# Weight preparation spread into the first sequence's attention phase, with the start-up loads reordered

A Trainium2 kernel in raw Bass, reviewed for correctness before it was run.

## The reference

~~~python
import numpy as np
import jax
import jax.numpy as jnp
def _softmax(x, axis=-1):
    return jax.nn.softmax(x, axis=axis)
def _gelu(x):
    return jax.nn.gelu(x, approximate=True)
def _silu(x):
    return jax.nn.silu(x)
def _sigmoid(x):
    return jax.nn.sigmoid(x)
def _layernorm(x, axis=-1, eps=1e-05):
    m = jnp.mean(x, axis=axis, keepdims=True)
    v = jnp.var(x, axis=axis, keepdims=True)
    return (x - m) / jnp.sqrt(v + eps)
def _scatter_add(tgt, idx, src, axis=0):
    return tgt.at[idx].add(src)
def _segment_sum(src, seg, n):
    return jax.ops.segment_sum(src, seg, n)
kernel_name = 'mk_hybrid_d1_jaxref_r4_a2e620'
def setup_inputs(seed: int=0):
    np.random.seed(seed)
    _w = jnp.asarray
    def _L0_attn_a_setup():
        import jax, jax.numpy as jnp
        import numpy as np
        N_HEADS = 16
        EPS = 1e-06
        def _feature_map(x):
            return jax.nn.elu(x) + 1.0
        key = jax.random.key(seed)
        k1, k2, k3 = jax.random.split(key, 3)
        B, S, D = (1, 512, 256)
        x = jax.random.normal(k1, (B, S, D), dtype=jnp.float32)
        causal_mask = jnp.tril(jnp.ones((S, S), dtype=bool))[None, None]
        W_qkv = jax.random.normal(k2, (D, 3 * D), dtype=jnp.float32) / np.sqrt(D)
        W_out = jax.random.normal(k3, (D, D), dtype=jnp.float32) / np.sqrt(D)
        return {'x': x, 'causal_mask': causal_mask, 'W_qkv': W_qkv, 'W_out': W_out}
    _L0_attn_a_in = _L0_attn_a_setup()
    def _L0_attn_b_setup():
        import jax, jax.numpy as jnp
        import numpy as np
        import math
        B, S, DIM = (2, 512, 256)
        H, KVH = (16, 4)
        HD = DIM // H
        WINDOW = 64
        ROPE_BASE = 10000.0
        EPS = 1e-06
        def _rms_norm(v):
            return v * jax.lax.rsqrt(jnp.mean(v * v, axis=-1, keepdims=True) + EPS)
        def _rope_tables(seqlen, dtype):
            inv_freq = 1.0 / ROPE_BASE ** (jnp.arange(0, HD, 2, dtype=jnp.float32) / HD)
            t = jnp.arange(seqlen, dtype=jnp.float32)
            freqs = jnp.outer(t, inv_freq)
            return (jnp.cos(freqs).astype(dtype)[None, None], jnp.sin(freqs).astype(dtype)[None, None])
        def _apply_rotary(v, cos, sin):
            half = v.shape[-1] // 2
            v1, v2 = (v[..., :half], v[..., half:])
            return jnp.concatenate((v1 * cos + v2 * sin, -v1 * sin + v2 * cos), axis=-1)
        key = jax.random.key(seed)
        ks = jax.random.split(key, 6)
        s = 0.02
        return {'x': jax.random.normal(ks[0], (B, S, DIM), jnp.float32), 'Wq': jax.random.normal(ks[1], (DIM, DIM), jnp.float32) * s, 'Wk': jax.random.normal(ks[2], (KVH * HD, DIM), jnp.float32) * s, 'Wv': jax.random.normal(ks[3], (KVH * HD, DIM), jnp.float32) * s, 'Wo': jax.random.normal(ks[4], (DIM, DIM), jnp.float32) * s, 'q_gain': jnp.ones((H,), jnp.float32), 'pair_mix': jnp.tile(jnp.eye(2, dtype=jnp.float32), (H // 2, 1, 1)) + 0.01 * jax.random.normal(ks[5], (H // 2, 2, 2), jnp.float32)}
    _L0_attn_b_in = _L0_attn_b_setup()
    def _L0_ffn_setup():
        import jax, jax.numpy as jnp
        import numpy as np
        EPS = 1e-05
        def _quantize(W):
            gamma = jnp.mean(jnp.abs(W))
            return jnp.clip(jnp.round(W / (gamma + EPS)), -1.0, 1.0)
        key = jax.random.key(seed)
        k_x, k_w1, k_b1, k_w2, k_b2 = jax.random.split(key, 5)
        n_embd = 256
        d_ff = 4 * n_embd
        B, S = (4, 1024)
        bound1 = 1.0 / np.sqrt(n_embd)
        bound2 = 1.0 / np.sqrt(d_ff)
        x = jax.random.normal(k_x, (B, S, n_embd), dtype=jnp.float32)
        W1 = jax.random.uniform(k_w1, (d_ff, n_embd), jnp.float32, -bound1, bound1)
        b1 = jax.random.uniform(k_b1, (d_ff,), jnp.float32, -bound1, bound1)
        W2 = jax.random.uniform(k_w2, (n_embd, d_ff), jnp.float32, -bound2, bound2)
        b2 = jax.random.uniform(k_b2, (n_embd,), jnp.float32, -bound2, bound2)
        return {'x': x, 'W1': W1, 'b1': b1, 'W2': W2, 'b2': b2}
    _L0_ffn_in = _L0_ffn_setup()
    _d = {'L0_attn_a_x': _L0_attn_a_in['x'], 'L0_attn_a_causal_mask': _L0_attn_a_in['causal_mask'], 'L0_attn_a_W_qkv': _L0_attn_a_in['W_qkv'], 'L0_attn_a_W_out': _L0_attn_a_in['W_out'], 'L0_attn_b_Wq': _L0_attn_b_in['Wq'], 'L0_attn_b_Wk': _L0_attn_b_in['Wk'], 'L0_attn_b_Wv': _L0_attn_b_in['Wv'], 'L0_attn_b_Wo': _L0_attn_b_in['Wo'], 'L0_attn_b_q_gain': _L0_attn_b_in['q_gain'], 'L0_attn_b_pair_mix': _L0_attn_b_in['pair_mix'], 'L0_ffn_W1': _L0_ffn_in['W1'], 'L0_ffn_b1': _L0_ffn_in['b1'], 'L0_ffn_W2': _L0_ffn_in['W2'], 'L0_ffn_b2': _L0_ffn_in['b2']}
    _x0 = _d['L0_attn_a_x']
    _d['L0_attn_a_x'] = jax.random.normal(jax.random.fold_in(jax.random.key(seed), 1), (32, 512, 256), dtype=_x0.dtype)
    del _x0
    return _d
def reference(L0_attn_a_x, L0_attn_a_causal_mask, L0_attn_a_W_qkv, L0_attn_a_W_out, L0_attn_b_Wq, L0_attn_b_Wk, L0_attn_b_Wv, L0_attn_b_Wo, L0_attn_b_q_gain, L0_attn_b_pair_mix, L0_ffn_W1, L0_ffn_b1, L0_ffn_W2, L0_ffn_b2):
    def _L0_attn_a_ref(x, causal_mask, W_qkv, W_out):
        import jax, jax.numpy as jnp
        import numpy as np
        N_HEADS = 16
        EPS = 1e-06
        def _feature_map(x):
            return jax.nn.elu(x) + 1.0
        B, S, D = x.shape
        H = N_HEADS
        hd = D // H
        qkv = x @ W_qkv
        q, k, v = jnp.split(qkv, 3, axis=-1)
        def to_heads(t):
            return t.reshape(B, S, H, hd).transpose(0, 2, 1, 3)
        q, k, v = (to_heads(q), to_heads(k), to_heads(v))
        phi_q = _feature_map(q)
        phi_k = _feature_map(k)
        k_cum = jnp.cumsum(phi_k, axis=2)
        kv = jnp.einsum('bhsi,bhsj->bhsij', phi_k, v)
        kv_cum = jnp.cumsum(kv, axis=2)
        numer = jnp.einsum('bhsi,bhsij->bhsj', phi_q, kv_cum)
        denom = jnp.einsum('bhsi,bhsi->bhs', phi_q, k_cum) + EPS
        attn_out = numer / denom[..., None]
        attn_out = attn_out.transpose(0, 2, 1, 3).reshape(B, S, D)
        return attn_out @ W_out
    def _L0_attn_b_ref(x, Wq, Wk, Wv, Wo, q_gain, pair_mix):
        import jax, jax.numpy as jnp
        import numpy as np
        import math
        B, S, DIM = (2, 512, 256)
        H, KVH = (16, 4)
        HD = DIM // H
        WINDOW = 64
        ROPE_BASE = 10000.0
        EPS = 1e-06
        def _rms_norm(v):
            return v * jax.lax.rsqrt(jnp.mean(v * v, axis=-1, keepdims=True) + EPS)
        def _rope_tables(seqlen, dtype):
            inv_freq = 1.0 / ROPE_BASE ** (jnp.arange(0, HD, 2, dtype=jnp.float32) / HD)
            t = jnp.arange(seqlen, dtype=jnp.float32)
            freqs = jnp.outer(t, inv_freq)
            return (jnp.cos(freqs).astype(dtype)[None, None], jnp.sin(freqs).astype(dtype)[None, None])
        def _apply_rotary(v, cos, sin):
            half = v.shape[-1] // 2
            v1, v2 = (v[..., :half], v[..., half:])
            return jnp.concatenate((v1 * cos + v2 * sin, -v1 * sin + v2 * cos), axis=-1)
        bsz, seqlen, dim = x.shape
        q = (x @ Wq.T).reshape(bsz, seqlen, H, HD).transpose(0, 2, 1, 3)
        k = (x @ Wk.T).reshape(bsz, seqlen, KVH, HD).transpose(0, 2, 1, 3)
        v = (x @ Wv.T).reshape(bsz, seqlen, KVH, HD).transpose(0, 2, 1, 3)
        q = _rms_norm(q)
        k = _rms_norm(k)
        cos, sin = _rope_tables(seqlen, q.dtype)
        q = _apply_rotary(q, cos, sin)
        k = _apply_rotary(k, cos, sin)
        q = q * q_gain.astype(q.dtype)[None, :, None, None]
        rep = H // KVH
        k_full = jnp.repeat(k, rep, axis=1)
        v_full = jnp.repeat(v, rep, axis=1)
        pos = jnp.arange(seqlen)
        mask = (pos[:, None] >= pos[None, :]) & (pos[:, None] - pos[None, :] < WINDOW)
        scale = 1.0 / math.sqrt(HD)
        scores = jnp.einsum('bhqd,bhkd->bhqk', q, k_full) * scale
        scores = jnp.where(mask[None, None], scores, jnp.finfo(scores.dtype).min)
        att = jax.nn.softmax(scores, axis=-1)
        y = jnp.einsum('bhqk,bhkd->bhqd', att, v_full)
        yp = y.reshape(bsz, H // 2, 2, seqlen, HD)
        y = jnp.einsum('bpitd,poi->bpotd', yp, pair_mix.astype(y.dtype)).reshape(bsz, H, seqlen, HD)
        out = y.transpose(0, 2, 1, 3).reshape(bsz, seqlen, dim) @ Wo.T
        return out
    def _L0_ffn_ref(x, W1, b1, W2, b2):
        import jax, jax.numpy as jnp
        import numpy as np
        EPS = 1e-05
        def _quantize(W):
            gamma = jnp.mean(jnp.abs(W))
            return jnp.clip(jnp.round(W / (gamma + EPS)), -1.0, 1.0)
        Wq1 = _quantize(W1)
        Wq2 = _quantize(W2)
        h = jax.nn.relu(jnp.einsum('bsd,fd->bsf', x, Wq1) + b1)
        out = jnp.einsum('bsf,df->bsd', h, Wq2) + b2
        return out
    x = L0_attn_a_x
    x = x + _L0_attn_a_ref(_layernorm(x, axis=-1), L0_attn_a_causal_mask, L0_attn_a_W_qkv, L0_attn_a_W_out)
    x = x + _L0_ffn_ref(_layernorm(x, axis=-1), L0_ffn_W1, L0_ffn_b1, L0_ffn_W2, L0_ffn_b2)
    x = x + _L0_attn_b_ref(_layernorm(x, axis=-1), L0_attn_b_Wq, L0_attn_b_Wk, L0_attn_b_Wv, L0_attn_b_Wo, L0_attn_b_q_gain, L0_attn_b_pair_mix)
    x = x + _L0_ffn_ref(_layernorm(x, axis=-1), L0_ffn_W1, L0_ffn_b1, L0_ffn_W2, L0_ffn_b2)
    return x
_drawn_inputs = setup_inputs
def setup_inputs(seed=0):
    import zlib
    import numpy as np
    out = dict(_drawn_inputs(seed))
    spreads = {'L0_attn_b_q_gain': (1.0, 0.6)}
    factors = {'L0_attn_b_Wq': 8.0,
     'L0_attn_b_Wk': 8.0,
     'L0_attn_b_Wv': 8.0,
     'L0_attn_b_Wo': 8.0,
     'L0_attn_b_pair_mix': 8.0,
     'L0_ffn_b1': 8.0,
     'L0_ffn_b2': 8.0}
    for name, (base, spread) in spreads.items():
        noise = np.random.default_rng([zlib.crc32(name.encode()), seed]).standard_normal(out[name].shape)
        drawn = base * np.exp(spread * noise) if base else spread * noise
        out[name] = jnp.asarray(drawn.astype(out[name].dtype))
    for name, factor in factors.items():
        out[name] = (out[name] * factor).astype(out[name].dtype)
    return out
~~~

## The kernel before

This version passed the check below.

Parts that the change does not touch are left out, as marked.

~~~python
from contextlib import ExitStack
import numpy as np
import concourse.bass as bass
from concourse import mybir
ALU = mybir.AluOpType
ACT = mybir.ActivationFunctionType
X = mybir.AxisListType.X
F32 = mybir.dt.float32
F32R = mybir.dt.float32r
BF16 = mybir.dt.bfloat16
P = 128
NSEQ, S, D = 32, 512, 256
NT = S // P
KB = D // P
H, HD = 16, 16
HB = H // KB
HV = HD + 1
VW = 2 * HD
FF = 4 * D
FB = FF // P
KVH = 4
REP = H // KVH
W = 64
NBL = S // W
QK = (H + KVH) * HD
NB = QK + KVH * HD
LN_EPS, A_EPS, RMS_EPS, Q_EPS = 1e-5, 1e-6, 1e-6, 1e-5
MASKED = -1e30
BR = 32
ROOT_SCALE = 0.375
UPS, DOWNS = 5, 4
ROOT_GUESS = 0x5F3759DF
SAFE_SCORE = 40.0
_WIDTHS = dict(ident=P, causal=P, heads=HB * HV, parity=2, qodd=P, qodd_rows=2 * P, qfirst_rows=2 * P, hot=2 * W,
# ... lines 35 to 39 left out
NCONST = _at
def constants():
# ... lines 42 to 52 left out
    put("qodd", np.where(np.tile(odd.T, (2, 1)), 0.0, MASKED))
# ... lines 54 to 66 left out
def build(nc, x, w_qkv, w_out, w_b, wo_b, gain, mix, w1, b1, w2, b2, const, out):
    with ExitStack() as ctx:
        def sb(name, shape, dt=F32):
            return ctx.enter_context(nc.sbuf_tensor(name, shape, dt))
        def sem(name):
            return ctx.enter_context(nc.semaphore(name))
        cst = sb("cst", [P, NCONST])
        C = {n: cst[:, a:b] for n, (a, b) in COL.items()}
# ... lines 75 to 154 left out
        Q = [ctx.enter_context(nc.psum_tensor(f"Q{n}", [P, S], F32)) for n in range(4)]
        HID = [ctx.enter_context(nc.psum_tensor(f"HID{n}", [P, S], F32)) for n in range(2)]
        Y = [ctx.enter_context(nc.psum_tensor(f"Y{n}", [P, S], F32)) for n in range(2)]
        st_a = a_s[:, 0].rearrange("p a n -> p (a n)")
        st_b = a_s[:, 1].rearrange("p a n -> p (a n)")
        st_wo, mixed = (st_b[:, n * 2 * D:(n + 1) * 2 * D].rearrange("p (o n) -> p o n", o=2) for n in range(2))
        st_wb = st_b[:, 4 * D:4 * D + KB * NB]
        st_ffn = ((x2[:].rearrange("p t d -> p (t d)"), x3[:].rearrange("p t d -> p (t d)")),
                  (ff.xn[:].rearrange("p t d -> p (t d)"), f_r[:].rearrange("p b n -> p (b n)")))
        gain_in, loaded_first, loaded, setup, rounded, abs_sums, setup_pe, thr_set, quantised, prepared, ones_set = (sem(n) for n in (
            "gain_loaded", "qkv_weights_loaded", "weights_loaded", "setup_steps", "weights_rounded", "abs_row_sums", "abs_sum_ready", "thresholds_ready",
            "quantise_steps", "weights_prepared", "constants_set"))
# ... lines 167 to 184 left out
        b_s = (b_s0, b_s1, b_s2, b_s3)
        AT_HID = (HID[0], HID[0])
        A_SCORES = B_SCORES = (Q[3], Q[0], Q[1], HID[1])
        ONE_HID, TWO_HID = (HID[0], HID[0]), (HID[0], HID[1])
        def turn_bank(t, j):
            return Q[3] if j and t == 0 else Q[2]
        QK_ORDER = (2, 3, 0, 1)
        def table(name, t, lo, hi):
            return C[name].rearrange("p (t d) -> p t d", t=NT)[:, t, lo:hi].unsqueeze(1).broadcast_to([P, H + KVH, hi - lo])
        block = ctx.enter_context(nc.Block())
        N_LOADS = 10
        N_PREPARED = 1
        class Step:
            def __init__(self, i):
                def there(j):
                    return j if not isinstance(j, int) or 0 <= j < NSEQ else None
                self.a, self.b, self.c, self.next_a = there(i), there(i - 1), there(i - 2), there(i + 1)
                self.last = isinstance(i, int) and i == NSEQ + 1
        def first_turn(s):
            return None if s is None else 0 if isinstance(s, int) and s == 0 else s * 2 - 1
        def second_turn(s):
            return None if s is None else 2 * NSEQ - 1 if isinstance(s, int) and s == NSEQ - 1 else s * 2 + 2
        def steps(engine, phase1, phase2):
            for i in (0, 1):
                phase1(Step(i))
                phase2(Step(i))
            with nc.Fori(2, NSEQ - 1, engines=[engine.engine], hint_back_edge=True) as i:
                phase1(Step(i))
                phase2(Step(i))
            for i in (NSEQ - 1, NSEQ):
                phase1(Step(i))
                phase2(Step(i))
            phase1(Step(NSEQ + 1))
        def both_ways(engine, program):
            engine.wait_ge(prepared, N_PREPARED)
            wide = engine.value_load(wide_i[0:1, 0:1], min_val=0, max_val=1)
            with engine.If(wide):
                program(True)
            with engine.Else():
                program(False)
        @block.sync
        def _(sp):
            sp.dma_start(gains[:, 0:H], gain.partition_broadcast(P)).then_inc(gain_in, 16)
            sp.dma_start(st_a[:, 0:KB * 3 * D].rearrange("p (k n) -> p k n", k=KB),
                         w_qkv.rearrange("(k p) n -> p k n", p=P)).then_inc(loaded_first, 16)
            sp.dma_start(cst[:], const).then_inc(loaded_first, 16)
            def load(a):
                if needed(a * NT):
                    sp.wait_ge(a_out, a * NT)
                src = x[a] if isinstance(a, int) else x[bass.ds(a, 1)].rearrange("o s d -> (o s) d")
                sp.dma_start(x0[:], src.rearrange("(t p) d -> p t d", p=P)).then_inc(x_in, 16)
            load(0)
            sp.wait_ge(x_in, 16)
            for half in range(KB):
                sp.dma_start(st_ffn[0][half], w1[half * P:(half + 1) * P]).then_inc(loaded, 16)
            for half in range(2):
                sp.dma_start(st_ffn[1][half].rearrange("p (k n) -> p k n", k=FB // 2),
                             w2[half * FF // 2:(half + 1) * FF // 2].rearrange("(k p) n -> p k n", p=P)).then_inc(loaded, 16)
            sp.dma_start(st_a[:, KB * 3 * D:KB * 4 * D].rearrange("p (k n) -> p k n", k=KB),
                         w_out.rearrange("(k p) n -> p k n", p=P)).then_inc(loaded, 16)
            sp.dma_start(st_wb.rearrange("p (k n) -> p k n", k=KB),
                         w_b.rearrange("(k p) n -> p k n", p=P)).then_inc(loaded, 16)
            sp.dma_start(st_wo, wo_b.rearrange("o p n -> p o n")).then_inc(loaded, 16)
            sp.dma_start(b1c[:], b1).then_inc(loaded, 16)
            sp.dma_start(b2f[:], b2.partition_broadcast(4 * BR)).then_inc(loaded, 16)
            sp.dma_start(mixc[:], mix).then_inc(loaded, 16)
            def store(c):
                sp.wait_ge(f_out, (second_turn(c) + 1) * 2)
                dst = out[c] if isinstance(c, int) else out[bass.ds(c, 1)].rearrange("o s d -> (o s) d")
                sp.dma_start(dst.rearrange("(t p) d -> p t d", p=P), x3[:]).then_inc(stored, 16)
            def phase1(s):
                if s.last:
                    store(s.c)
            def shift_v(b):
                sp.wait_ge(b_v_s, (b + 1) * NT)
                sp.dma_start(b_vm[0:W, 1:NT], b_v[W:P, 0:NT - 1]).then_inc(b_vm_s, 16)
                sp.dma_start(b_vm[W:P, 1:NT], b_v[0:W, 1:NT]).then_inc(b_vm_s, 16)
            def phase2(s):
                if s.b is not None:
# ... lines 264 to 266 left out
                if s.next_a is not None:
                    load(s.next_a)
            steps(sp, phase1, phase2)
            sp.wait_ge(stored, 16 * NSEQ)
        @block.tensor
        def _(pe):
            pe.wait_ge(ones_set, 5)
            def sum_rows():
                pe.wait_ge(abs_sums, 4)
                for half in range(2):
                    mm = pe.matmul(Y[0][:, 0:2], ones_f[:], gsum[:, half::2], start=(half == 0), stop=(half == 1))
                mm.then_inc(setup_pe, 1)
            def three(dst, lhs, rhs, n, start=True, last=True, loose=False):
                mm = None
                for k in range(n):
                    (lh, ll), (rh, rl) = lhs(k), rhs(k)
                    for j, (a, b) in enumerate(((lh, rh), (lh, rl), (ll, rh))):
                        mm = pe.matmul(dst, a, b, start=(start and k == 0 and j == 0), stop=(last and k == n - 1 and j == 2),
                                       skip_group_check=loose)
                return mm
# ... lines 287 to 397 left out
            def program(guarded):
                def phase1(s):
# ... lines 400 to 462 left out
                    def numer(ch, pair):
                        pe.wait_ge(a_sm, a * 16 + 4 * ch + 2 * pair + 2)
                        for r in (2 * pair, 2 * pair + 1):
                            cols = slice(r * P, (r + 1) * P)
                            for j in range(4):
                                k, e = divmod(j, 2)
                                mm = pe.matmul(Q[3][VW * j:VW * (j + 1), cols], a_v[:, ch, k * HB + 2 * r + e, :],
                                               a_s[:, ch % 2, r, j * P:(j + 1) * P],
                                               start=(r == 0), stop=True, skip_group_check=True)
                                if r == 3:
                                    mm.then_inc(a_o, 1)
                    def turn_numer(ch):
# ... lines 475 to 479 left out
                        if ch:
                            for k in range(KB):
                                pe.matmul(before[:, :, k, :, 0:HV], a_qT[:, k, ch * P:(ch + 1) * P],
                                          a_state[:, ch - 1, k].rearrange("p (r e) j -> p r e j", r=4),
                                          start=(k == 0), stop=False, skip_group_check=True)
                        pe.wait_ge(a_ne, a * NT + ch + 1)
                        for r in range(4):
                            mm = pe.matmul(Q[2][:, r * P:(r + 1) * P], a_nT[:, r], ident, is_transpose=True,
                                           start=(ch == 0 and r == 0), stop=True, skip_group_check=True)
                        mm.then_inc(a_nt, 1)
                    def turn_y(ch):
# ... lines 491 to 497 left out
                              lambda k: (wout_h[:, k, :], wout_l[:, k, :]), KB).then_inc(a_p, 1)
                    if a is None:
                        alone(own, carry, s.last)
                        if s.b is not None:
                            norm_for_b(s)
                            for t in range(NT):
                                qkv(s.b, t, NSEQ)
                        return
                    up(5)
                    qk(a, 2)
                    values(0)
                    down(4)
                    up(6)
                    down(5)
                    qk(a, 3)
                    up(7)
                    values(1)
                    turn_keys(0)
                    own_norm()
                    turn_keys(1)
                    down(6)
                    state(0)
                    scores(0)
                    up(0)
                    state(1)
                    down(7)
                    numer(0, 0)
                    state(2)
                    numer(0, 1)
                    up(1)
                    turn_numer(0)
                    scores(1)
                    up(2)
                    turn_y(0)
                    down(0)
                    project(0)
                    numer(1, 0)
# ... lines 535 to 729 left out
                    scores(3)
                    next_norm(1)
                    turn_numer(2)
                    down(2)
                    turn_y(2)
                    numer(3)
                    qk(s.next_a, 0, b)
                    project(2)
                    up(3)
                    turn_numer(3)
                    qk(s.next_a, 1, b)
                    turn_y(3)
                    up(4)
                    down(3)
                    project(3)
                norm_transpose(at, 0, Q)
                qk(0, 0)
                qk(0, 1)
                sum_rows()
                steps(pe, phase1, phase2)
            both_ways(pe, program)
        @block.scalar
        def _(act):
            def round_first():
                act.wait_ge(loaded_first, 32)
                act.activation(wqkv_h[:], st_a[:, 0:KB * 3 * D].rearrange("p (k n) -> p k n", k=KB), ACT.Copy).then_inc(rounded, 1)
            def round_rest():
                act.wait_ge(loaded, 16 * N_LOADS)
                act.activation(wout_h[:], st_a[:, KB * 3 * D:KB * 4 * D].rearrange("p (k n) -> p k n", k=KB), ACT.Copy).then_inc(rounded, 1)
                act.activation(wb_h[:], st_wb.rearrange("p (k n) -> p k n", k=KB), ACT.Copy).then_inc(rounded, 1)
                act.wait_ge(setup, 6)
                act.activation(wob_h[:], mixed, ACT.Copy).then_inc(rounded, 1)
            def norm_hi(n, turn, banks, halves=range(2)):
                for hf in halves:
                    act.wait_ge(n.turned, turn * 2 + hf + 1)
                    act.activation(n.xh[:, :, hf * D:(hf + 1) * D],
                                   banks[hf][:, :].rearrange("p (k n) -> p k n", k=KB), ACT.Copy).then_inc(n.hi, 1)
# ... lines 767 to 983 left out
                round_first()
                norm_hi(at, 0, Q)
                round_rest()
                steps(act, phase1, phase2)
            both_ways(act, program)
        @block.vector
        def _(dve):
            dve.wait_ge(gain_in, 16)
            dve.tensor_reduce(wide_f[:, 0:1], gains[:, 0:H], X, ALU.max, apply_absolute_value=True).then_inc(setup, 1)
            dve.wait_ge(setup, 1)
            dve.tensor_scalar(wide_f[:, 1:2], wide_f[:, 0:1], SAFE_SCORE / HD ** 0.5, None, ALU.is_le).then_inc(setup, 1)
            dve.wait_ge(setup, 2)
            dve.tensor_scalar(wide_i[:], wide_f[:, 1:2], -1.0, 1.0, ALU.mult, ALU.add).then_inc(prepared, 1)
            def prepare_first():
                dve.wait_ge(loaded_first, 32)
                dve.wait_ge(rounded, 1)
                dve.tensor_tensor(wqkv_l[:], st_a[:, 0:KB * 3 * D].rearrange("p (k n) -> p k n", k=KB), wqkv_h[:],
                                  ALU.subtract).then_inc(prepared, 1)
            def prepare_rest():
                dve.wait_ge(loaded, 16 * N_LOADS)
                for i in range(2):
                    dve.tensor_scalar(mixed[:, i, :], st_wo[:, 0, :], mixc[:, i:i + 1], None, ALU.mult).then_inc(setup, 1)
                dve.tensor_copy(b2r[:], b2f[:].unsqueeze(1).broadcast_to([4 * BR, 2, D])).then_inc(prepared, 1)
                dve.wait_ge(setup, 4)
                for i in range(2):
                    dve.scalar_tensor_tensor(out=mixed[:, i, :], in0=st_wo[:, 1, :], scalar=mixc[:, 2 + i:3 + i],
                                             in1=mixed[:, i, :], op0=ALU.mult, op1=ALU.add).then_inc(setup, 1)
                for j in range(2):
                    for half in range(2):
                        dve.tensor_reduce(gsum[:, 2 * j + half:2 * j + half + 1], st_ffn[j][half], X, ALU.add,
                                          apply_absolute_value=True).then_inc(abs_sums, 1)
                dve.wait_ge(rounded, 4)
                for hi, lo, src in ((wout_h, wout_l, st_a[:, KB * 3 * D:KB * 4 * D].rearrange("p (k n) -> p k n", k=KB)),
                                    (wb_h, wb_l, st_wb.rearrange("p (k n) -> p k n", k=KB)), (wob_h, wob_l, mixed)):
                    dve.tensor_tensor(lo[:], src, hi[:], ALU.subtract).then_inc(prepared, 1)
                dve.wait_ge(prepared, 6)
                for low in (slice(BR, 2 * BR), slice(3 * BR, 4 * BR)):
                    dve.tensor_tensor(b2r[low], b2f[low].unsqueeze(1).broadcast_to([BR, 2, D]), b2r[low], ALU.subtract).then_inc(prepared, 1)
                dve.wait_ge(setup_pe, 1)
                dve.tensor_scalar(thr[:, 0:2], Y[0][:, 0:2], 1.0 / (FF * D), Q_EPS, ALU.mult, ALU.add).then_inc(setup, 1)
                dve.wait_ge(setup, 7)
                dve.tensor_scalar(thr[:, 2:4], thr[:, 0:2], -0.5, None, ALU.mult).then_inc(setup, 1)
                dve.wait_ge(setup, 8)
                dve.tensor_scalar(thr[:, 0:2], thr[:, 0:2], 0.5, None, ALU.mult).then_inc(thr_set, 1)
                dve.wait_ge(ones_set, 5)
                dve.tensor_copy(ident_b[:], ident).then_inc(prepared, 1)
                dve.tensor_copy(ident_r[:], ident).then_inc(prepared, 1)
                dve.tensor_scalar(neg_ident[:], ident, -1.0, None, ALU.mult).then_inc(prepared, 1)
                dve.tensor_copy(qfirst_rows[:], C["qfirst_rows"].rearrange("p (m k) -> p m k", m=2)).then_inc(prepared, 1)
                dve.tensor_copy(qodd_rows[:], C["qodd_rows"].rearrange("p (m k) -> p m k", m=2)).then_inc(prepared, 1)
                dve.tensor_copy(hot[:], C["hot"].rearrange("p (m q) -> p m q", m=2)).then_inc(prepared, 1)
                dve.tensor_copy(qmask[:], C["qodd"]).then_inc(prepared, 1)
                dve.tensor_scalar(share[:], ones_f[0:4 * BR, :], 1.0 / BR, None, ALU.mult).then_inc(prepared, 1)
                dve.tensor_scalar(gains[:, 0:H], gains[:, 0:H], HD ** -0.5 * ROOT_SCALE, None, ALU.mult).then_inc(prepared, 1)
            def norm_stats(n, turn, src, tiles):
                if tiles[0] == 0 and needed(turn * NT):
                    dve.wait_ge(n.stats, turn * NT)
                    dve.wait_ge(n.ready, turn)
                    dve.wait_ge(n.normed, turn * NT)
                for t in tiles:
                    dve.bn_stats(n.st[:, t, :], src[:, t, :]).then_inc(n.bn, 1)
                for t in tiles:
                    dve.wait_ge(n.bn, turn * NT + t + 1)
                    dve.sem_inc(dve_gate)
                    dve.bn_aggr(n.mv[:, t, :], n.st[:, t, :]).then_inc(n.stats, 1)
            def norm_apply(n, turn, src):
# ... lines 1050 to 1052 left out
                for t in range(NT):
                    dve.tensor_scalar(n.xn[:, t, :], src[:, t, :], n.mv[:, t, 0:1], n.rstd[:, t:t + 1],
                                      ALU.subtract, ALU.mult).then_inc(n.normed, 1)
            def norm_lo(n, turn, banks, halves=range(2)):
                for hf in halves:
                    dve.wait_ge(n.hi, turn * 2 + hf + 1)
                    dve.tensor_tensor(n.xl[:, :, hf * D:(hf + 1) * D], banks[hf][:, :].rearrange("p (k n) -> p k n", k=KB),
                                      n.xh[:, :, hf * D:(hf + 1) * D], ALU.subtract).then_inc(n.lo, 1)
            def f_lo_part(turn, fb):
                if turn is not None:
                    dve.wait_ge(f_act, turn * FB + fb + 1)
                    if needed(turn * FB + fb - 1):
                        dve.wait_ge(f_w2, turn * FB + fb - 1)
                    dve.tensor_tensor(f_hl[:, fb % 2, :], f_r[:, fb % 2, :], f_hh[:, fb % 2, :], ALU.subtract).then_inc(f_lo, 1)
            def f_apply(turn, src):
                if turn is not None:
# ... lines 1069 to 1072 left out
            def f_finish(turn, src, dst):
                if turn is not None:
                    dve.wait_ge(f_w2, (turn + 1) * FB)
                    for y in range(2):
                        dve.tensor_tensor(dst[:, 2 * y:2 * y + 2, :], Y[y][:, :].rearrange("p (t n) -> p t n", t=2),
                                          src[:, 2 * y:2 * y + 2, :], ALU.add).then_inc(f_out, 1)
            def finish_first(s):
                if s.b is not None:
# ... lines 1081 to 1111 left out
            def program(guarded):
                def phase1(s):
                    a, own, carry = s.a, second_turn(s.c), first_turn(s.b)
                    turn_b = second_turn(s.b)
                    def low(fb):
                        f_lo_part(own if fb < UPS else carry, fb)
                    def own_apply():
# ... lines 1119 to 1130 left out
                    def phi(j):
# ... lines 1132 to 1135 left out
                        dve.scalar_tensor_tensor(out=dst, in0=a_eq[:, j % 2, :], scalar=1.0, in1=a_relu[:, j % 2, :],
                                                 op0=ALU.min, op1=ALU.add).then_inc(a_ph, 1)
                    def by_parity(m):
                        dve.wait_ge(a_ph, a * 4 + 2 + m + 1)
# ... lines 1140 to 1142 left out
                    def mask(ch, tiles=range(4)):
                        if tiles[0] == 0 and needed(a * NT + ch - 1):
                            dve.wait_ge(a_o, (a * NT + ch - 1) * 4)
                        for r in tiles:
                            dve.wait_ge(a_sc[r], a * NT + ch + 1)
                            dve.tensor_tensor(a_s[:, ch % 2, r, :].rearrange("p (h q) -> p h q", h=4),
                                              A_SCORES[r][:, :].rearrange("p (h q) -> p h q", h=4),
                                              causal.unsqueeze(1).broadcast_to([P, 4, P]), ALU.mult).then_inc(a_sm, 1)
                    def state(ch):
                        dve.wait_ge(a_u, a * 3 + ch + 1)
                        if ch == 0 and needed(a * NT * 4):
                            dve.wait_ge(a_o, a * NT * 4)
                        for k in range(KB):
# ... lines 1156 to 1159 left out
                    def normalise(ch):
                        o = Q[2][:, :].rearrange("p (h j) -> p h j", h=H)
                        steps_before = a * 2 * NT + 2 * ch
                        dve.wait_ge(a_nt, a * NT + ch + 1)
                        dve.tensor_scalar(a_den[:, 0, :], o[:, :, HD], A_EPS, None, ALU.add).then_inc(a_dn, 1)
                        dve.wait_ge(a_dn, steps_before + 1)
                        dve.reciprocal(a_den[:, 1, :], a_den[:, 0, :]).then_inc(a_dn, 1)
# ... lines 1167 to 1169 left out
                        dve.tensor_tensor(a_y[:].rearrange("p (h j) -> p h j", h=H), o[:, :, 0:HD],
                                          a_den[:, 1, :].unsqueeze(2).broadcast_to([P, H, HD]), ALU.mult).then_inc(a_yn, 1)
                    def y_lo(ch):
                        dve.wait_ge(a_h, a * NT + ch + 1)
                        dve.tensor_tensor(a_yl[:], Q[2][:, 0:D].rearrange("p (k n) -> p k n", k=KB), a_yh[:],
                                          ALU.subtract).then_inc(a_l, 1)
                    def residual(ch):
                        dve.wait_ge(a_p, a * NT + ch + 1)
                        if ch == 0 and carry is not None:
                            dve.wait_ge(f_out, (carry + 1) * 2)
                        dve.tensor_tensor(x1[:, ch, :], Q[2][:, 0:D], x0[:, ch, :], ALU.add).then_inc(a_out, 1)
                    def f1_stats(ch):
                        dve.wait_ge(a_out, a * NT + ch + 1)
                        norm_stats(ff, first_turn(a), x1, [ch])
                    if a is None:
                        if s.last:
                            alone(own, x3, None, None, None, None, None, True)
                            finish_second(s)
                        else:
                            alone(own, x3, carry, lambda: finish_first(s), lambda: stats_for_b(s),
                                  lambda: norm_apply(at, turn_b, x2), lambda: norm_lo(at, turn_b, Q), False)
                        return
                    low(5)
                    phi(0)
                    phi(1)
                    phi(2)
                    own_apply()
                    by_parity(0)
                    low(6)
                    phi(3)
                    by_parity(1)
                    low(7)
                    own_norm_lo()
                    state(0)
                    mask(0)
                    state(1)
                    finish_first(s)
                    state(2)
                    next_stats()
                    normalise(0)
                    low(0)
                    mask(1, (0, 1))
                    y_lo(0)
                    mask(1, (2, 3))
                    low(1)
                    residual(0)
                    next_apply()
                    normalise(1)
                    mask(2, (0, 1))
                    y_lo(1)
                    mask(2, (2, 3))
                    next_norm_lo(0)
                    residual(1)
                    low(2)
                    next_norm_lo(1)
                    normalise(2)
                    mask(3, (0, 1))
                    mask(3, (2, 3))
                    y_lo(2)
                    low(3)
                    residual(2)
                    f1_stats(0)
# ... lines 1232 to 1234 left out
                    y_lo(3)
                    low(4)
                    residual(3)
                    f1_stats(3)
                def phase2(s):
                    b, own, carry = s.b, first_turn(s.a), second_turn(s.c)
                    turn_a = first_turn(s.next_a)
                    def low(fb):
                        f_lo_part(own if fb < UPS else carry, fb)
                    def own_apply():
# ... lines 1245 to 1257 left out
                    def sums(t):
# ... lines 1259 to 1261 left out
                        dve.tensor_reduce(b_ss[:, t, :], b_sq[:, t % 2].rearrange("p (h j) -> p h j", j=HD), X,
                                          ALU.add).then_inc(b_ss_s, 1)
                    def roots(group):
                        tiles = (slice(0, 1), slice(1, NT))[group]
# ... lines 1266 to 1268 left out
                        var, root, t = b_var[:, tiles], b_root[:, tiles], b_step[:, tiles]
                        dve.tensor_scalar(var, b_ss[:, tiles], 1.0 / HD, RMS_EPS, ALU.mult, ALU.add).then_inc(b_ch, 1)
                        dve.wait_ge(b_ch, step + 1)
                        dve.tensor_scalar(root.bitcast(mybir.dt.int32), var.bitcast(mybir.dt.int32),
                                          -0.5, float(ROOT_GUESS), ALU.mult, ALU.add).then_inc(b_ch, 1)
                        dve.wait_ge(b_ch, step + 2)
                        dve.tensor_tensor(t, root, root, ALU.mult).then_inc(b_ch, 1)
                        dve.wait_ge(b_ch, step + 3)
                        dve.tensor_tensor(t, t, var, ALU.mult).then_inc(b_ch, 1)
                        dve.wait_ge(b_ch, step + 4)
                        dve.scalar_tensor_tensor(out=t, in0=t, scalar=-10.0 / 3.0, in1=t, op0=ALU.add, op1=ALU.mult).then_inc(b_ch, 1)
                        dve.wait_ge(b_ch, step + 5)
                        dve.scalar_tensor_tensor(out=root, in0=t, scalar=5.0, in1=root, op0=ALU.add, op1=ALU.mult).then_inc(b_ch, 1)
                        dve.wait_ge(b_ch, step + 6)
                        dve.scalar_tensor_tensor(out=t, in0=root, scalar=-0.5 * ROOT_SCALE ** 2, in1=root,
# ... lines 1284 to 1286 left out
                        dve.wait_ge(b_ch, step + 8)
                        dve.scalar_tensor_tensor(out=root, in0=t, scalar=1.5, in1=root, op0=ALU.add, op1=ALU.mult).then_inc(b_ch, 1)
                        dve.wait_ge(b_ch, step + 9)
                        if group == 0 and needed(b * NT):
# ... lines 1291 to 1300 left out
                    def rotate(t):
                        j = b * NT + t
                        dve.wait_ge(b_rc_s, j + 1)
                        dve.wait_ge(b_ro, j + 1)
                        dve.tensor_tensor(b_qn[:, t % 2], b_qn[:, t % 2], b_rsn[:, t % 2], ALU.add).then_inc(b_rot, 1)
                    def norm_qk(t):
                        j = b * NT + t
# ... lines 1308 to 1311 left out
                        dve.tensor_tensor(b_qr[:, t % 2], b_qn[:, t % 2],
                                          b_rs[:, t, :].unsqueeze(2).broadcast_to([P, H + KVH, HD]), ALU.mult).then_inc(b_qr_s, 1)
                    def stack_lo(t):
                        dve.wait_ge(b_hi, (b * NT + t + 1) * 2)
                        dve.tensor_tensor(b_qs[:, t % 2, :, 1, :], b_qr[:, t % 2, 0:H, :], b_qs[:, t % 2, :, 0, :], ALU.subtract)
                        dve.tensor_tensor(b_ks[:, t % 2, 1], b_qr[:, t % 2, H:, :].unsqueeze(2).broadcast_to([P, KVH, 2, HD]),
                                          b_ks[:, t % 2, 0], ALU.subtract).then_inc(b_lo, 1)
                    def maxima(bl):
                        nk = W if bl == 0 else P
# ... lines 1321 to 1329 left out
                    def normalise(t):
# ... lines 1331 to 1336 left out
                        dve.tensor_tensor(b_y[:].rearrange("p (h j) -> p h j", j=HD), o[:, :, 0:HD],
                                          b_den[:].unsqueeze(2).broadcast_to([P, H, HD]), ALU.mult).then_inc(b_yn, 1)
                    def y_lo(t):
                        dve.wait_ge(b_h2, b * NT + t + 1)
                        dve.tensor_tensor(b_yl[:], Q[2][:, 0:D].rearrange("p (k n) -> p k n", k=2), b_yh[:],
                                          ALU.subtract).then_inc(b_l2, 1)
                    def residual(t):
                        dve.wait_ge(b_pp, b * NT + t + 1)
                        if t == 0 and needed(b * 16):
                            dve.wait_ge(stored, b * 16)
                        dve.tensor_tensor(x3[:, t, :], Q[2][:, 0:D], x2[:, t, :], ALU.add).then_inc(b_out, 1)
                    def f2_stats(t):
                        dve.wait_ge(b_out, b * NT + t + 1)
# ... lines 1350 to 1374 left out
                    own_apply()
                    low(7)
                    rotate(2)
                    own_norm_lo(0)
# ... lines 1379 to 1390 left out
                    norm_qk(3)
                    low(0)
                    f2_stats(0)
                    next_stats()
                    normalise(1)
                    low(1)
                    if guarded:
                        maxima(4)
# ... lines 1399 to 1402 left out
                    next_apply()
                    low(2)
                    f2_stats(1)
                    next_norm_lo(0)
                    if guarded:
                        maxima(6)
                        maxima(7)
                    normalise(2)
                    next_norm_lo(1)
                    y_lo(2)
                    residual(2)
                    f2_stats(2)
                    normalise(3)
                    low(3)
                    y_lo(3)
                    low(4)
                    residual(3)
                    f2_stats(3)
                dve.wait_ge(x_in, 16)
                norm_stats(at, 0, x0, range(NT))
                prepare_first()
                norm_apply(at, 0, x0)
                norm_lo(at, 0, Q)
                prepare_rest()
                steps(dve, phase1, phase2)
            both_ways(dve, program)
        @block.gpsimd
        def _(pool):
            pool.memset(ones_f[:], 1.0).then_inc(ones_set, 1)
            pool.memset(mhalf[:], -0.5).then_inc(ones_set, 1)
            pool.memset(gains[:, H:], ROOT_SCALE).then_inc(ones_set, 1)
            pool.memset(a_v[:, :, :, HD:HV], 1.0)
            pool.memset(a_v[:, :, :, HV:VW], 0.0).then_inc(ones_set, 1)
            pool.memset(b_v[:, :, :, HD:HV], 1.0)
            pool.memset(b_v[:, :, :, HV:VW], 0.0).then_inc(ones_set, 1)
            def quantise():
                pool.wait_ge(thr_set, 1)
                for j, dst in enumerate((w1t, w2t)):
                    flat = dst[:].rearrange("p k n -> p (k n)")
                    for half in range(2):
                        src, part, n = st_ffn[j][half], flat[:, half * 1024:(half + 1) * 1024], 3 * (2 * j + half)
                        pool.sem_inc(pool_gate)
                        pool.tensor_scalar(part, src, thr[:, j:j + 1], None, ALU.is_gt).then_inc(quantised, 1)
# ... lines 1446 to 1448 left out
                        pool.wait_ge(quantised, n + 2)
                        pool.tensor_tensor(part, part, src, ALU.subtract).then_inc(quantised, 1)
            def root(tmp, chain, start, dst, ready):
                v, y, u = tmp[:, 0, :], tmp[:, 1, :], tmp[:, 2, :]
# ... lines 1453 to 1459 left out
                pool.sem_inc(pool_gate)
                pool.tensor_scalar(u, u, -0.5, 1.5, ALU.mult, ALU.add).then_inc(chain, 1)
                pool.wait_ge(chain, start + 5)
                last = pool.tensor_tensor(dst, y, u, ALU.mult)
                last.then_inc(ready, 1)
            def norm_rstd(n, turn):
# ... lines 1466 to 1468 left out
                pool.sem_inc(pool_gate)
                pool.tensor_scalar(n.tmp[:, 0, :], n.mv[:, :, 1], 1.0, LN_EPS, ALU.mult, ALU.add).then_inc(n.chain, 1)
                root(n.tmp, n.chain, turn * 5, n.rstd[:], n.ready)
            def program(guarded):
# ... lines 1473 to 1527 left out
def kernel(**inputs):
# ... lines 1529 to 1536 left out
    aps = [nc.dram_tensor(n, a.shape, F32, kind="ExternalInput").ap() for n, a in arrays.items()]
    out = nc.dram_tensor("out", (NSEQ, S, D), F32, kind="ExternalOutput").ap()
# ... lines 1539 to 1542 left out
~~~

## The change

The change shortens the kernel's start. The first input sequence is loaded before the constants and the QKV weights. The work that used to sit between the first layer norm and the main loop is split into `mix_weights`, `weight_sums`, `low_weights`, `thresholds` and `small_tables`. Most of these pieces, together with the tensor engine's `sum_rows`, now run at chosen points inside phase 1 of step 0, marked by `s.first`. Attention on the first sequence therefore starts while the FFN thresholds, low-order weight halves and small tables are still being built.

~~~diff
--- before.py
+++ after.py
@@ -199,8 +199,9 @@
                 def there(j):
                     return j if not isinstance(j, int) or 0 <= j < NSEQ else None
                 self.a, self.b, self.c, self.next_a = there(i), there(i - 1), there(i - 2), there(i + 1)
                 self.last = isinstance(i, int) and i == NSEQ + 1
+                self.first = isinstance(i, int) and i == 0
         def first_turn(s):
             return None if s is None else 0 if isinstance(s, int) and s == 0 else s * 2 - 1
         def second_turn(s):
             return None if s is None else 2 * NSEQ - 1 if isinstance(s, int) and s == NSEQ - 1 else s * 2 + 2
@@ -224,17 +225,17 @@
                 program(False)
         @block.sync
         def _(sp):
             sp.dma_start(gains[:, 0:H], gain.partition_broadcast(P)).then_inc(gain_in, 16)
-            sp.dma_start(st_a[:, 0:KB * 3 * D].rearrange("p (k n) -> p k n", k=KB),
-                         w_qkv.rearrange("(k p) n -> p k n", p=P)).then_inc(loaded_first, 16)
-            sp.dma_start(cst[:], const).then_inc(loaded_first, 16)
             def load(a):
                 if needed(a * NT):
                     sp.wait_ge(a_out, a * NT)
                 src = x[a] if isinstance(a, int) else x[bass.ds(a, 1)].rearrange("o s d -> (o s) d")
                 sp.dma_start(x0[:], src.rearrange("(t p) d -> p t d", p=P)).then_inc(x_in, 16)
             load(0)
+            sp.dma_start(cst[:], const).then_inc(loaded_first, 16)
+            sp.dma_start(st_a[:, 0:KB * 3 * D].rearrange("p (k n) -> p k n", k=KB),
+                         w_qkv.rearrange("(k p) n -> p k n", p=P)).then_inc(loaded_first, 16)
             sp.wait_ge(x_in, 16)
             for half in range(KB):
                 sp.dma_start(st_ffn[0][half], w1[half * P:(half + 1) * P]).then_inc(loaded, 16)
             for half in range(2):
@@ -512,8 +513,10 @@
                     qk(a, 3)
                     up(7)
                     values(1)
                     turn_keys(0)
+                    if s.first:
+                        sum_rows()
                     own_norm()
                     turn_keys(1)
                     down(6)
                     state(0)
@@ -744,9 +747,8 @@
                     project(3)
                 norm_transpose(at, 0, Q)
                 qk(0, 0)
                 qk(0, 1)
-                sum_rows()
                 steps(pe, phase1, phase2)
             both_ways(pe, program)
         @block.scalar
         def _(act):
@@ -998,35 +1000,39 @@
                 dve.wait_ge(loaded_first, 32)
                 dve.wait_ge(rounded, 1)
                 dve.tensor_tensor(wqkv_l[:], st_a[:, 0:KB * 3 * D].rearrange("p (k n) -> p k n", k=KB), wqkv_h[:],
                                   ALU.subtract).then_inc(prepared, 1)
-            def prepare_rest():
+            def mix_weights():
                 dve.wait_ge(loaded, 16 * N_LOADS)
                 for i in range(2):
                     dve.tensor_scalar(mixed[:, i, :], st_wo[:, 0, :], mixc[:, i:i + 1], None, ALU.mult).then_inc(setup, 1)
-                dve.tensor_copy(b2r[:], b2f[:].unsqueeze(1).broadcast_to([4 * BR, 2, D])).then_inc(prepared, 1)
                 dve.wait_ge(setup, 4)
                 for i in range(2):
                     dve.scalar_tensor_tensor(out=mixed[:, i, :], in0=st_wo[:, 1, :], scalar=mixc[:, 2 + i:3 + i],
                                              in1=mixed[:, i, :], op0=ALU.mult, op1=ALU.add).then_inc(setup, 1)
-                for j in range(2):
-                    for half in range(2):
-                        dve.tensor_reduce(gsum[:, 2 * j + half:2 * j + half + 1], st_ffn[j][half], X, ALU.add,
-                                          apply_absolute_value=True).then_inc(abs_sums, 1)
+            def weight_sums(j):
+                dve.wait_ge(loaded, 16 * N_LOADS)
+                for half in range(2):
+                    dve.tensor_reduce(gsum[:, 2 * j + half:2 * j + half + 1], st_ffn[j][half], X, ALU.add,
+                                      apply_absolute_value=True).then_inc(abs_sums, 1)
+            def low_weights():
                 dve.wait_ge(rounded, 4)
                 for hi, lo, src in ((wout_h, wout_l, st_a[:, KB * 3 * D:KB * 4 * D].rearrange("p (k n) -> p k n", k=KB)),
                                     (wb_h, wb_l, st_wb.rearrange("p (k n) -> p k n", k=KB)), (wob_h, wob_l, mixed)):
                     dve.tensor_tensor(lo[:], src, hi[:], ALU.subtract).then_inc(prepared, 1)
-                dve.wait_ge(prepared, 6)
-                for low in (slice(BR, 2 * BR), slice(3 * BR, 4 * BR)):
-                    dve.tensor_tensor(b2r[low], b2f[low].unsqueeze(1).broadcast_to([BR, 2, D]), b2r[low], ALU.subtract).then_inc(prepared, 1)
+            def thresholds():
                 dve.wait_ge(setup_pe, 1)
                 dve.tensor_scalar(thr[:, 0:2], Y[0][:, 0:2], 1.0 / (FF * D), Q_EPS, ALU.mult, ALU.add).then_inc(setup, 1)
                 dve.wait_ge(setup, 7)
                 dve.tensor_scalar(thr[:, 2:4], thr[:, 0:2], -0.5, None, ALU.mult).then_inc(setup, 1)
                 dve.wait_ge(setup, 8)
                 dve.tensor_scalar(thr[:, 0:2], thr[:, 0:2], 0.5, None, ALU.mult).then_inc(thr_set, 1)
+            def small_tables():
                 dve.wait_ge(ones_set, 5)
+                dve.tensor_copy(b2r[:], b2f[:].unsqueeze(1).broadcast_to([4 * BR, 2, D])).then_inc(prepared, 1)
+                dve.wait_ge(prepared, 6)
+                for low in (slice(BR, 2 * BR), slice(3 * BR, 4 * BR)):
+                    dve.tensor_tensor(b2r[low], b2f[low].unsqueeze(1).broadcast_to([BR, 2, D]), b2r[low], ALU.subtract).then_inc(prepared, 1)
                 dve.tensor_copy(ident_b[:], ident).then_inc(prepared, 1)
                 dve.tensor_copy(ident_r[:], ident).then_inc(prepared, 1)
                 dve.tensor_scalar(neg_ident[:], ident, -1.0, None, ALU.mult).then_inc(prepared, 1)
                 dve.tensor_copy(qfirst_rows[:], C["qfirst_rows"].rearrange("p (m k) -> p m k", m=2)).then_inc(prepared, 1)
@@ -1191,18 +1197,25 @@
                         return
                     low(5)
                     phi(0)
                     phi(1)
+                    if s.first:
+                        weight_sums(1)
                     phi(2)
                     own_apply()
                     by_parity(0)
                     low(6)
                     phi(3)
                     by_parity(1)
+                    if s.first:
+                        thresholds()
+                        low_weights()
                     low(7)
                     own_norm_lo()
                     state(0)
                     mask(0)
+                    if s.first:
+                        small_tables()
                     state(1)
                     finish_first(s)
                     state(2)
                     next_stats()
@@ -1422,9 +1435,10 @@
                 norm_stats(at, 0, x0, range(NT))
                 prepare_first()
                 norm_apply(at, 0, x0)
                 norm_lo(at, 0, Q)
-                prepare_rest()
+                mix_weights()
+                weight_sums(0)
                 steps(dve, phase1, phase2)
             both_ways(dve, program)
         @block.gpsimd
         def _(pool):
~~~

## The check

The check is the build for the chip, then a run in the instruction-level simulator with its race detector on. The run must end, and the outputs must be finite and agree with the reference within bounds. The ways it can end:

A. it passes
B. a data race: two accesses to the same memory (SBUF, PSUM or DRAM) that nothing orders, a PSUM bank conflict among them
C. a semaphore race: a wait that different increments can meet, or an increment or clear that is not ordered with a wait and can change what the wait sees
D. deadlock or hang: instructions wait on each other for ever, whether the build finds the cycle, the simulator stops, or the run times out
E. NaN or inf turns up in an output or on the way
F. wrong values: finite, but they differ from the reference by more than the check allows
G. a read of memory that was never written or still holds another tile's data, or an access out of bounds
H. the build refuses the kernel: no space, an operand or instruction that the hardware rules do not allow, or a check of the builder such as low-precision accumulation
I. the chip stops the program with an error

## The review, before the run

**Staging memory reused by the scores (least trusted).** `st_a` and `st_b` are `a_s[:, 0]` and `a_s[:, 1]`, which `mask` overwrites.
- W_out is staged in columns 1536:2048 of `st_a`, which is exactly `a_s[:, 0, 3, :]`. `low_weights()` reads it for `wout_l`, and `mask(0)` writes it at r=3. Program order is right, because `low_weights()` precedes `mask(0)`.
- ACT's reads of the staging are closed by `dve.wait_ge(rounded, 4)`.
- Before the change, `dve.wait_ge(prepared, 6)` also stood between the DVE's own read and that write. It now sits in `small_tables()`, after `mask(0)`. What remains is a read followed by a write on the same in-order engine, with `wb_l`, `wob_l`, `state(0)` and three masks between them.
- The data is safe. A detector that demands a semaphore even for a same-engine write after read would object, unless a wait inside `state` covers it. The code elsewhere does wait in such cases, for example on `setup` 8 before the in-place `thr` update.
- `st_b` and `mixed` are overwritten only by `mask(1)`, after the wait on 6.

**`prepared` counts.** The order is now `wide_i` 1, `wqkv_l` 2, `wout_l` 3, `wb_l` 4, `wob_l` 5, `b2r` copy 6. The wait for 6 therefore still covers the `b2r` copy. The two in-place `b2r` rows make 7 and 8, and the total is unchanged at 17. Each weight half made in `low_weights()` arrives one count earlier than before, so any unseen wait for one of them with an old threshold stays sufficient.

**`setup` counts.** The sequence is 2 at the start, 4 and 6 in `mix_weights`, then 7 and 8 in `thresholds`. ACT's wait for 6 is met before the loop, as before.

**Deadlock.**
- PE reaches `sum_rows()` after `qk(a, 3)`, `values(1)` and `turn_keys(0)`, and needs `abs_sums` 4. The DVE supplies two before the loop and two after `phi(1)`.
- DVE `thresholds()` needs `setup_pe` 1. Everything before it on the DVE (`phi(0..3)` and `by_parity`) depends on PE work issued before `sum_rows()`.
- Pool quantises after `thr_set`. Its part of the FFN norm in step 0 comes after `f1_stats`, so the later threshold should not block the DVE.
- `small_tables()` waits only on `ones_set` and its own copies.

**PSUM.** `sum_rows` writes `Y[0][:, 0:2]`. In step 0 phase 1 both `own` and `carry` are None, so no FFN `down` touches Y. The FFN's first use of Y in phase 2 needs weights quantised after `thr_set`, which follows the DVE read of `Y[0]`.

**Readiness of results.** `project(0)` needs `wout_l` and follows `y_lo(0)`, which comes after `low_weights` on the DVE. The tables serve the FFN and attention B, which first run in later phases. The doubtful case is an attention-A transpose before `mask(0)` that uses `ident_b` or `ident_r`. The visible A transpose, in `turn_numer`, uses plain `ident` from `cst`.

**FFN staging.** x2, x3, `ff.xn` and `f_r` stay untouched in step 0 until after quantisation. `norm_apply(ff, 0, …)` needs Pool's rstd, which should follow `quantise()` in Pool order.

**DMA.** `loaded_first` still has two DMAs and is waited at 32. `x_in` still gets 16 for sequence 0. Swapping the load order breaks no dependence.

**Trip selection.** `self.first` is true only for the Python integer 0, so the `Fori` body and the tail steps do not repeat the setup. The guarded and unguarded programs each contain it once, and only one runs.

**Numerics, shapes, dtypes.** Every moved instruction keeps its operands.

The chances are A 0.60, B 0.25, C 0.02, D 0.06, E 0.01, F 0.02, G 0.03, H 0.005, I 0.005.

Forecast: A.

## The result

The version failed with a data race.

~~~text
RaceCondition: Single-core race (core 0)
WRITE(a_s) without proper synchronization with prior op READ(a_s) which is DVE instruction #38, but this WRITE is only synchronized with DVE instructions through #36.
Prior Instruction I-13258 : DVE TensorTensor wait:S[weights_rounded]>=4 out=[dt.float32r@wout_l_set:[[512, 128], [1, 512]]] in=[dt.float32@a_s_set+1536:[[4096, 128], [1, 512]], dt.float32r@wout_h_set:[[512, 128], [1, 512]]] op=AluOpType.subtract  update:S[weights_prepared]++1
Current Instruction I-13271 : DVE TensorTensor wait:S[a_scores_rows_3]>=1 out=[dt.float32@a_s_set+1536:[[4096, 128], [1, 512]]] in=[dt.float32@HID1_set:[[512, 128], [1, 512]], dt.float32@cst_set+128:[[1290, 128], [0, 4], [1, 128]]] op=AluOpType.mult  update:S[a_scores_masked]++1
~~~

## The repair

A later version passed the same check. Against the failing version:

~~~diff
--- before.py
+++ after.py
@@ -1013,18 +1013,19 @@
                 dve.wait_ge(loaded, 16 * N_LOADS)
                 for half in range(2):
                     dve.tensor_reduce(gsum[:, 2 * j + half:2 * j + half + 1], st_ffn[j][half], X, ALU.add,
                                       apply_absolute_value=True).then_inc(abs_sums, 1)
             def low_weights():
                 dve.wait_ge(rounded, 4)
                 for hi, lo, src in ((wout_h, wout_l, st_a[:, KB * 3 * D:KB * 4 * D].rearrange("p (k n) -> p k n", k=KB)),
                                     (wb_h, wb_l, st_wb.rearrange("p (k n) -> p k n", k=KB)), (wob_h, wob_l, mixed)):
                     dve.tensor_tensor(lo[:], src, hi[:], ALU.subtract).then_inc(prepared, 1)
+                dve.wait_ge(prepared, 5)
             def thresholds():
                 dve.wait_ge(setup_pe, 1)
                 dve.tensor_scalar(thr[:, 0:2], Y[0][:, 0:2], 1.0 / (FF * D), Q_EPS, ALU.mult, ALU.add).then_inc(setup, 1)
                 dve.wait_ge(setup, 7)
                 dve.tensor_scalar(thr[:, 2:4], thr[:, 0:2], -0.5, None, ALU.mult).then_inc(setup, 1)
                 dve.wait_ge(setup, 8)
                 dve.tensor_scalar(thr[:, 0:2], thr[:, 0:2], 0.5, None, ALU.mult).then_inc(thr_set, 1)
             def small_tables():
                 dve.wait_ge(ones_set, 5)
~~~

## Why

**The shared bytes.** W_out is staged in `st_a[:, KB * 3 * D:KB * 4 * D]`, which is columns 1536 to 2048, and `st_a` is `a_s[:, 0]`. In step 0, `mask(0)` writes its r=3 tile to `a_s[:, 0, 3, :]`, which is the same 512 columns. The message shows `a_s_set+1536` with 512 elements on both sides.

**The two instructions.** The reader is the first subtraction in `low_weights()`, the one that makes `wout_l`. Its own increment is `.then_inc(prepared, 1)`. The writer is the r=3 trip of `mask(0)`. The only wait printed on it is `a_scores_rows_3` at 1, which is not a semaphore that the reader raises. Both run on the vector engine, reader first in program order.

**What used to order them.** In the old `prepare_rest()`, `dve.wait_ge(prepared, 6)` stood directly after the three subtractions. The counts were `wide_i` 1, `wqkv_l` 2, the `b2r` copy 3 and the subtractions 4, 5 and 6. That wait existed for `b2r`, but it also proved that the staged weights had been read before any mask ran.

**What the change did.** The `b2r` copy and the wait moved together into `small_tables()`, which is called after `mask(0)`. The subtractions now raise `prepared` to 3, 4 and 5. Nothing that reaches the r=3 write waits for 3 or more. The waits in `thresholds()` now come before the subtraction and cannot cover it; in the old order the waits for `setup` 7 and 8 also followed the subtractions.

**The numbers in the message.** The reader is #38. The instruction before it in program order is the final `thr[:, 0:2]` update, which signals only `thr_set`. The one before that writes `thr[:, 2:4]` and raises `setup` to 8, which the vector engine then waits for. So "only synchronized with DVE instructions through #36" fits `dve.wait_ge(setup, 8)` as the last wait by which the engine learned of its own progress. That match is read from the order of the code; the numbers cannot be counted from the start, because some instructions are in lines left out.

**The repair.** It adds one line, `dve.wait_ge(prepared, 5)`, at the end of `low_weights()`. The count reaches 5 only when `wout_l`, `wb_l` and `wob_l` have all completed. Every later vector instruction, `mask(0)` included, comes after that wait. The read is then finished before the bytes are overwritten, so the missing order is supplied and the checker is not merely silenced.

**What did not have to change.** The repair leaves the reordered loads, the moved `sum_rows()`, the split `weight_sums`, and the places of `thresholds()` and `small_tables()` as they were, and that version passed. The staging in `st_b` was not the fault reported. The first mask that writes there is `mask(1)`, and it follows the wait for 6 in `small_tables()`.

**Not settled.** The failing run stopped at the race, so no run shows whether its outputs would have been right.

## On a chip

Probably only the checker objects: the read comes first on one engine, and at least `wb_l`, `wob_l` and three masks stand between it and the write. This rests on the code and on the Trainium skill's page "VectorE: DVE Perf Modes", which says the next operation does not start until the pipe is empty, except that one that is not held starts earlier, and whose measured cases of stale data between two operations are reads after writes that one intervening operation removes. No measurement of a write after a read between two operations is shown, so harm is not strictly excluded.

## The review in hindsight

The review named the cause and chose another letter. It put the staging memory first, worked out that columns 1536:2048 are `a_s[:, 0, 3, :]`, and saw that the wait for 6 now sits after `mask(0)`.

The step that went wrong is the forecast drawn after "The data is safe" and "A detector that demands a semaphore even for a same-engine write after read would object, unless a wait inside `state` covers it". The second sentence was right; the forecast treated in-order issue as enough, although the check includes a race detector, or counted on a covering wait that no visible line provided. The waits visible in `state` and `mask` are on `a_u`, `a_o` and `a_sc`, with `a_o` skipped where nothing is needed, and none of them is `prepared`.

The review's own example pointed the other way. `dve.wait_ge(setup, 8)` guards the same kind of hazard: `thr[:, 0:2]` is overwritten after the same engine has read it. That the code spends a wait there is at most a hint that the detector may want one for such a hazard.

The counts of `prepared` and `setup` were right, and the conclusions on deadlock and on `st_b` held, though `mask(3)` writes `st_b` as well as `mask(1)`. The repaired version keeps that order and passed.

## What to carry to other kernels

When a straight-line preamble is split and its pieces are moved, list for each wait that moves everything it ordered, not only the data it was written for. Here a wait meant for `b2r` also proved that the staged weights had been read before their memory was reused, and the later `setup` waits that stood behind the same reads moved ahead of them. Under this race detector, program order does not order a write after a read between two compute instructions of the vector engine, so check that a wait which proves the read complete, such as one on a semaphore that the reader raised, or an explicit drain stands before a later overwrite. Recompute the count such a wait needs: it was 6 in the old order and 5 after the move.
